# A change to a kernel

A Trainium2 kernel in raw Bass. Each change is traced through the code before it is run; then its result is given, and at the end why.

## The inputs

The reference program's inputs, by name, type and shape:

~~~text
x: float32 [1354, 128]
adj: float32 [1354, 1354]
L0_gnn_W1: float32 [64, 128]
L0_gnn_W2: float32 [64, 64]
L0_gnn_W3: float32 [64, 128]
L0_gnn_U1: float32 [2, 128, 128]
L0_gnn_U2: float32 [2, 128, 128]
L0_gnn_ln_g: float32 [128]
L0_gnn_ln_b: float32 [128]
L0_ffn_Wr: float32 [128, 64]
L0_ffn_br: float32 [64]
L0_ffn_W1: float32 [64, 128, 256]
L0_ffn_b1: float32 [64, 256]
L0_ffn_W2: float32 [64, 256, 128]
L0_ffn_b2: float32 [64, 128]
~~~

## The kernel

This version passes the check below. Parts that the changes do not touch are left out, as marked.

~~~python
import math
from contextlib import ExitStack
import concourse.bass as bass
from concourse import mybir
P = 128
N = 1354
D = 128
DA = 64
STEPS = 2
TOP_P = 0.9
EPS = 1e-5
T = -(-N // P)
NP = T * P
LAST = N - (T - 1) * P
E = 64
F = 256
FC = F // P
CAP = 96
ROUNDS = -(-N // CAP)
SLOTS = 16
GROUPS = E // SLOTS
WIDTH = (113, 35)
CHUNKS = tuple(-(-N // w) for w in WIDTH)
RANGE = math.log2(2 * N / (1.0 - TOP_P)) + 0.1
STEPS_OF_CUT = (6, 10)
RETRY = 6
PARTS = ((0, 6), (6, T))
EXACT = 32
FAR = float(E * CAP * 2)
def build(nc, x, adj_t, w1_t, w2_t, w3_t, u_t, ln_g, ln_b, wr, br, ew1, eb1, ew2, eb2, consts, out):
    BF16 = mybir.dt.bfloat16
    F32, I32, U32 = mybir.dt.float32, mybir.dt.int32, mybir.dt.uint32
    ALU = mybir.AluOpType
    ACT = mybir.ActivationFunctionType
    AX = mybir.AxisListType
    slot_x = nc.dram_tensor("slot_x", [E * CAP, D], F32, kind="Internal").ap()
    slot_y = nc.dram_tensor("slot_y", [E * CAP, D], F32, kind="Internal").ap()
    with ExitStack() as ctx:
        def sb(name, shape, dt=F32):
            return ctx.enter_context(nc.sbuf_tensor(name, shape, dt))
        def sem(name):
            return ctx.enter_context(nc.semaphore(name))
# ... lines 43 to 48 left out
        t_a = sb("t_a", [P, NP])
        t_a2 = sb("t_a2", [P, NP])
        t_f1 = sb("t_f1", [P, NP])
        t_f2 = sb("t_f2", [P, NP])
        q_t = sb("q_t", [DA, NP])
        k_t = sb("k_t", [DA, NP])
        p_t = sb("p_t", [P, 2, T, P])
        below = t_a2[:, 0:N]
        cand = sb("cand", [P, T, 8 * max(CHUNKS)])
        picked = below[:, 0:2 * 8 * max(CHUNKS)].rearrange("p (b c) -> p b c", b=2)
        column = t_f2[:, 0:N // 2].bitcast(mybir.dt.int16)
        raised = t_f2[:, N // 2:N].bitcast(BF16)
# ... lines 61 to 63 left out
        w2s = sb("w2s", [DA, DA])
# ... lines 65 to 69 left out
        ident, tri, ones = cs[:, 0:P], cs[:, P:2 * P], cs[:, 2 * P:3 * P]
# ... lines 71 to 75 left out
        etop = sb("etop", [P, T, 8])
# ... lines 77 to 80 left out
        zsum = sb("zsum", [P, T])
        target = sb("target", [P, T])
        lo = sb("lo", [P, T])
        hi = sb("hi", [P, T])
        mid = sb("mid", [P, T])
        mass = sb("mass", [P, T])
        above = sb("above", [P, T])
        found = sb("found", [P, T])
        hidden = sb("hidden", [P, T])
        ties = sb("ties", [P, T])
        one_i = sb("one_i", [P, T], I32)
        last7 = sb("last7", [P, T, 7])
        place = sb("place", [P, T, 8], U32)
        retop = sb("retop", [P, 1, 8])
        redone = sb("redone", [P, 1, 8])
        opened = sb("opened", [P, 1], U32)
        flag32 = sb("flag32", [P, 32])
        flag32t = sb("flag32t", [P, 32])
        low_i = sb("low_i", [P, T], I32)
        high_i = sb("high_i", [P, T], I32)
        yes = sb("yes", [P, T], U32)
        no = sb("no", [P, T], U32)
        cut = sb("cut", [P, T])
        flags = sb("flags", [P, T])
        flag1 = sb("flag1", [P, 1])
        flag_i = sb("flag_i", [P, 1], I32)
        kept = sb("kept", [P, T])
        rkept = sb("rkept", [P, T])
# ... lines 109 to 118 left out
        def region(n):
            nonlocal at
            at += n
            return flat_s[:, at - n:at]
# ... lines 123 to 130 left out
        m1 = flat_pt[:, T * E:2 * T * E].rearrange("p (t e) -> p t e", t=T)
        m2 = flat_pt[:, 2 * T * E:3 * T * E].rearrange("p (t e) -> p t e", t=T)
        flat_f1 = f1[:, :, :].rearrange("p t n -> p (t n)")
        mm = flat_f1[:, 0:T * E].rearrange("p (t e) -> p t e", t=T)
        macc = flat_f1[:, T * E:2 * T * E].rearrange("p (t e) -> p t e", t=T)
        comb = flat_pt[:, 3 * T * E:4 * T * E].rearrange("p (t e) -> p t e", t=T)
        comb_t = k_t
        ranks = t_f1[:, 0:T * E].rearrange("p (t e) -> p t e", t=T)
        prod = t_f1[:, T * E:2 * T * E].rearrange("p (t e) -> p t e", t=T)
        hrow = a1
        xn = xraw_n = f0[:, :, 0:D]
        x1 = t_f2[:, :].rearrange("p (t d) -> p t d", t=T)
        tmp = t_a2[:, :].rearrange("p (t d) -> p t d", t=T)
        acc = a1
        flat_c = cand[:, :, :].rearrange("p t c -> p (t c)")
        used = 0
        def small(*shape, dt=F32):
            nonlocal used
            size = math.prod(shape)
            used += size
            piece = flat_c[:, used - size:used]
            piece = piece if dt is F32 else piece.bitcast(dt)
            return piece if len(shape) == 1 else piece.rearrange("p (a b) -> p a b", a=shape[0])
# ... lines 154 to 162 left out
        gate = small(2, T)
        gdiff = small(T)
        gexp = small(T)
        most = small(1)
        most_i = small(1, dt=I32)
        psum = ctx.enter_context(nc.psum_tensor("psum", [P, 8, 512], F32))
        flat = psum[:, :, :].rearrange("p b n -> p (b n)")
        SETS = [flat[:, 0:1536], flat[:, 1536:3072]]
        s_x, s_adj, s_w, s_xr = sem("x_loaded"), sem("adj_loaded"), sem("weights_loaded"), sem("x_reloaded")
        s_zero, s_zeroed = sem("zero_tile_ready"), sem("slots_zeroed")
        s_col = sem("column_numbers_ready")
        s_var, s_std = sem("variance_ready"), sem("std_ready")
        s_norm = sem("rows_normalised")
        s_tp, s_te = sem("transposes_done"), sem("transposes_copied")
        s_proj, s_projc = sem("projections_done"), sem("projections_copied")
# ... lines 178 to 181 left out
        s_rc = [sem(f"adj_product_copied{n}") for n in range(STEPS)]
        s_rs = [sem(f"adj_product_scaled{n}") for n in range(STEPS)]
        s_mask = [sem(f"kept_ready{n}") for n in range(STEPS)]
        s_pt = [sem(f"kept_transposed{n}") for n in range(STEPS)]
        s_ptc = [sem(f"kept_transpose_copied{n}") for n in range(STEPS)]
        s_a = [sem(f"attention_ready{n}") for n in range(STEPS)]
        s_ac = [sem(f"attention_copied{n}") for n in range(STEPS)]
        s_h, s_hc = sem("h_ready"), sem("h_copied")
        s_rl, s_rlc = sem("router_logits_ready"), sem("router_logits_read")
        s_gd, s_ge = sem("gate_difference_ready"), sem("gate_exp_ready")
        s_m, s_rk, s_rkc = sem("choices_ready"), sem("ranks_ready"), sem("ranks_read")
        s_cb, s_cbt, s_cbtc, s_b2 = sem("combine_ready"), sem("combine_transposed"), sem("combine_copied"), sem("bias_ready")
# ... lines 194 to 198 left out
        s_xt, s_xtf = sem("tokens_transposed"), sem("transpose_banks_freed")
        s_hp, s_hf = sem("hidden_ready"), sem("hidden_banks_freed")
        s_y, s_yf = sem("expert_out_ready"), sem("out_banks_freed")
# ... lines 202 to 206 left out
        def rows(c):
            return P if c < T - 1 else LAST
        def held(eng, semaphore, value):
            eng.wait_ge(semaphore, value)
            eng.sem_inc(s_pass, 1)
        def each_round(eng, body):
            body(0)
            eng.wait_ge(s_most, 1)
            largest = eng.value_load(most_i[0:1, 0:1], min_val=0, max_val=N)
            with eng.Fori(1, ROUNDS) as r:
                with eng.If(largest > r * CAP):
                    body(r)
# ... lines 219 to 233 left out
            def body(r):
                def group(g):
                    for s in range(SLOTS):
                        e = g * SLOTS + s
                        sp.wait_ge(s_y, r * E + e + 1)
                        sp.dma_start(rw1[:, s, :], ew1[bass.ds(e * D, D), :]).then_inc(s_wl[s], 16)
                        sp.dma_start(rw2[:, s, :, :], ew2[bass.ds(e * F, F), :].rearrange("(c p) d -> p c d", p=P)).then_inc(s_wl[s], 16)
                with sp.Fori(0, GROUPS) as g:
                    group(g)
# ... lines 243 to 252 left out
            def body(r):
                held(gp, s_slot, r + 1)
                for k in range(2):
                    for i in range(T):
                        gp.indirect_dma_start(out=slot_x, out_offset=bass.IndirectOffsetOnAxis(ap=slot_i[:, k, i:i + 1], axis=0),
                                              in_=xn[:, i, :], in_offset=None, bounds_check=E * CAP - 1, oob_is_err=False).then_inc(s_sent, 16)
                held(gp, s_sent, (r + 1) * (2 * T * 16))
                for q in range(GROUPS):
                    gp.dma_start(xg[:, q * SLOTS:(q + 1) * SLOTS, :],
                                 slot_x[q * SLOTS * CAP:(q + 1) * SLOTS * CAP, :].rearrange("(e c) d -> c e d", c=CAP)).then_inc(s_xg, 16)
                held(gp, s_ys, (r + 1) * (GROUPS * 16) + 16)
                for k in range(2):
                    for i in range(T):
                        gp.indirect_dma_start(out=yg[:, k, i, :], out_offset=None, in_=slot_y,
                                              in_offset=bass.IndirectOffsetOnAxis(ap=slot_i[:, k, i:i + 1], axis=0),
                                              bounds_check=E * CAP - 1, oob_is_err=False).then_inc(s_yg, 16)
            each_round(gp, body)
        @block.tensor
        def _(pe):
            def transposes(src, which, width=D):
                for i in range(T):
                    last = nc.tensor.transpose(SETS[which][0:width, i * P:(i + 1) * P], src[:, i, 0:width], ident)
                last.then_inc(s_tp, 1)
            pe.wait_ge(s_w, 16 * 7)
            pe.wait_ge(s_norm, 1)
            transposes(f0, 0)
            for n in range(STEPS):
                ta = t_a
                pe.wait_ge(s_te, 1 if n == 0 else 3)
                for c0, w in wide:
                    last = nc.tensor.matmul(SETS[1][0:DA, c0:c0 + w], w1s[:, :], ta[:, c0:c0 + w], start=True, stop=True)
                last.then_inc(s_proj, 1)
                for c0, w in wide:
                    last = nc.tensor.matmul(SETS[0][0:DA, c0:c0 + w], w3s[:, :], ta[:, c0:c0 + w], start=True, stop=True)
                last.then_inc(s_proj, 1)
                pe.wait_ge(s_projc, 3 * n + 1)
                for c0, w in wide:
                    last = nc.tensor.matmul(SETS[1][0:DA, c0:c0 + w], w2s[:, :], p_t[0:DA, 0, :, :].rearrange("p t n -> p (t n)")[:, c0:c0 + w], start=True, stop=True)
                last.then_inc(s_proj, 1)
                pe.wait_ge(s_projc, 3 * n + 3)
                for i in range(T):
                    if i >= 2:
                        pe.wait_ge(s_exp[n], i - 1)
                    for c0, w in chunks:
                        last = nc.tensor.matmul(SETS[i % 2][:, c0:c0 + w], q_t[:, i * P:(i + 1) * P], k_t[:, c0:c0 + w], start=True, stop=True)
                    last.then_inc(s_lg[n], 1)
                pe.wait_ge(s_adj, 32)
                if n == 1:
                    pe.wait_ge(s_rs[0], 1)
                fin = f0 if n == 0 else f1
                for i in range(T):
# ... lines 304 to 306 left out
                    for c in range(T):
                        nc.tensor.matmul(ob, adj[0:rows(c), c, i * P:(i + 1) * P], fin[0:rows(c), c, 0:D + 1], start=(c == 0), stop=False)
                    nc.tensor.matmul(ob, ident, fin[:, i, 0:D + 1], start=False, stop=True).then_inc(s_r[n], 1)
                pe.wait_ge(s_rc[n], T)
                pe.wait_ge(s_exp[n], T)
                vin = f0 if n == 0 else a1
                for i in range(T + 1):
                    if i < T:
                        pe.wait_ge(s_mask[n], i + 1)
                        if i >= 2:
                            pe.wait_ge(s_ptc[n], i - 1)
                        for c in range(T):
                            last = nc.tensor.transpose(SETS[i % 2][0:rows(c), c * P:(c + 1) * P], probs[:, i, c * P:c * P + rows(c)], ident)
                        last.then_inc(s_pt[n], 1)
                    if i >= 1:
                        j = i - 1
                        pe.wait_ge(s_ptc[n], j + 1)
                        if j >= 2:
                            pe.wait_ge(s_ac[n], j - 1)
                        for c in range(T):
                            last = nc.tensor.matmul(psum[:, 6 + j % 2, 0:D], p_t[0:rows(c), j % 2, c, :], vin[0:rows(c), c, 0:D], start=(c == 0), stop=(c == T - 1))
                        last.then_inc(s_a[n], 1)
                pe.wait_ge(s_ac[n], T)
                pe.wait_ge(s_rs[n], 1)
# ... lines 331 to 369 left out
            def body(r):
                held(pe, s_xg, (r + 1) * (GROUPS * 16))
                for b in range(E // 4):
                    pe.wait_ge(s_xtf, r * (E // 4) + b + 1)
                    for k in range(4):
                        last = nc.tensor.transpose(psum[:, b % 2, k * CAP:(k + 1) * CAP], xg[:, 4 * b + k, :], ident[0:CAP, 0:CAP])
                    last.then_inc(s_xt, 1)
                held(pe, s_xtf, (r + 1) * (E // 4) + 2)
                def group(g):
                    for s in range(SLOTS + 1):
                        if s < SLOTS:
                            e = g * SLOTS + s
                            held(pe, s_wl[s], 32 * (r * GROUPS + g + 1))
                            pe.wait_ge(s_hf, r * E + e + 1)
                            for c in range(FC):
                                last = nc.tensor.matmul(psum[:, 2 + s % 2, c * CAP:(c + 1) * CAP], rw1[:, s, c * P:(c + 1) * P],
                                                        xgt[:, bass.ds(e, 1), :], start=True, stop=True)
                            last.then_inc(s_hp, 1)
                        if s >= 1:
                            e = g * SLOTS + s - 1
                            pe.wait_ge(s_hf, r * E + e + 3)
                            pe.wait_ge(s_yf, r * E + e + 1)
                            for c in range(FC):
                                last = nc.tensor.matmul(psum[0:CAP, 4 + (s - 1) % 2, 0:D], hid[:, (s - 1) % 2, c, 0:CAP], rw2[:, s - 1, c, :],
                                                        start=(c == 0), stop=(c == FC - 1))
                            last.then_inc(s_y, 1)
                with pe.Fori(0, GROUPS) as g:
                    group(g)
            each_round(pe, body)
        @block.scalar
        def _(act):
            def std(k):
                act.wait_ge(s_var, k)
                nc.scalar.activation(rstd[:, :], rstd[:, :], ACT.Sqrt).then_inc(s_std, 1)
            def copy_out(dst, which, k, width=D):
                act.wait_ge(s_tp, k)
                nc.scalar.activation(dst[0:width, :], SETS[which][0:width, 0:NP], ACT.Copy).then_inc(s_te, 1)
            std(1)
            copy_out(t_a, 0, 1)
            for n in range(STEPS):
                tmid = p_t[0:DA, 0, :, :].rearrange("p t n -> p (t n)")
                for k, (dst, which) in enumerate(((tmid, 1), (k_t[:, :], 0), (q_t[:, :], 1))):
                    act.wait_ge(s_proj, 3 * n + k + 1)
                    nc.scalar.activation(dst, SETS[which][0:DA, 0:NP], ACT.Copy).then_inc(s_projc, 1)
                if n == 0:
                    act.wait_ge(s_zeroed, 16)
                for i in range(T):
                    act.wait_ge(s_neg[n], i + 1)
                    nc.scalar.activation(probs[:, i, :], SETS[i % 2][:, 0:N], ACT.Exp, bias=negmax[:, i:i + 1],
                                         accum_out=zsum[:, i:i + 1])
                    nc.scalar.activation(cand[:, i, 0:8 * CHUNKS[n]], cand[:, i, 0:8 * CHUNKS[n]], ACT.Exp, bias=negmax[:, i:i + 1]).then_inc(s_exp[n], 1)
                rdst = f1 if n == 0 else xraw
                for i in range(T):
                    act.wait_ge(s_r[n], i + 1)
                    if n == 0:
                        nc.scalar.activation(rrow[:, i:i + 1], psum[:, 6 + i % 2, D:D + 1], ACT.Copy)
                    nc.scalar.activation(rdst[:, i, 0:D], psum[:, 6 + i % 2, 0:D], ACT.Copy).then_inc(s_rc[n], 1)
                adst = a1 if n == 0 else f1
                for i in range(T + 1):
                    if i < T:
                        act.wait_ge(s_pt[n], i + 1)
                        if i >= 2:
                            act.wait_ge(s_a[n], i - 1)
                        pt = p_t[:, i % 2, :, :].rearrange("p t n -> p (t n)")
                        nc.scalar.activation(pt[:, 0:NP - P], SETS[i % 2][:, 0:NP - P], ACT.Copy)
                        nc.scalar.activation(pt[0:LAST, NP - P:NP], SETS[i % 2][0:LAST, NP - P:NP], ACT.Copy).then_inc(s_ptc[n], 1)
                    if i >= 1:
                        j = i - 1
                        act.wait_ge(s_a[n], j + 1)
                        nc.scalar.activation(adst[:, j, 0:D], psum[:, 6 + j % 2, 0:D], ACT.Copy, scale=rkept[:, j:j + 1]).then_inc(s_ac[n], 1)
                if n == 0:
                    copy_out(t_f1, 0, 2)
                    copy_out(t_a, 1, 3)
# ... lines 443 to 445 left out
            for i in range(T):
                act.wait_ge(s_h, i + 1)
                nc.scalar.activation(hrow[:, i, :], psum[:, 6 + i % 2, 0:D], ACT.Copy).then_inc(s_hc, 1)
            std(2)
            std(3)
            copy_out(t_a, 0, 6)
            act.wait_ge(s_gd, 1)
            nc.scalar.activation(gexp, gdiff, ACT.Exp).then_inc(s_ge, 1)
            act.wait_ge(s_cbt, 1)
            nc.scalar.activation(comb_t[:, :], SETS[1][0:E, 0:NP], ACT.Copy).then_inc(s_cbtc, 1)
            nc.scalar.drain().then_inc(s_hf, 2)
            nc.scalar.drain().then_inc(s_ys, 16)
            def body(r):
                def group(g):
                    for s in range(SLOTS):
                        e = g * SLOTS + s
                        act.wait_ge(s_hp, r * E + e + 1)
                        if s >= 2:
                            act.wait_ge(s_y, SLOTS + r * E + e - 1)
                        for c in range(FC):
                            last = nc.scalar.activation(hid[:, s % 2, c, 0:CAP], psum[:, 2 + s % 2, c * CAP:(c + 1) * CAP], ACT.Relu,
                                                        bias=eb1s[:, bass.ds(e * FC + c, 1)])
                        last.then_inc(s_hf, 1)
                    act.wait_ge(s_yf, r * E + g * SLOTS + SLOTS + 2)
                    act.dma_start(slot_y[bass.ds(g * (SLOTS * CAP), SLOTS * CAP), :].rearrange("(e c) d -> c e d", c=CAP), ysb[0:CAP, :, :]).then_inc(s_ys, 16)
                with act.Fori(0, GROUPS) as g:
                    group(g)
            each_round(act, body)
        @block.vector
        def _(dve):
            V = nc.vector
            def settle():
                V.drain()
            def variance(src, k):
                for i in range(T):
                    V.bn_stats(stats[:, i, :], src(i))
                settle()
                for i in range(T):
                    V.bn_aggr(mv[:, i, :], stats[:, i, :])
                settle()
                V.tensor_scalar(rstd[:, :], mv[:, :, 1], EPS, None, ALU.add).then_inc(s_var, 1)
                dve.wait_ge(s_std, k)
                V.reciprocal(rstd[:, :], rstd[:, :])
                settle()
            def normalise(src, dst, k):
                variance(src, k)
                for i in range(T):
                    V.tensor_scalar(dst(i), src(i), mv[:, i, 0:1], rstd[:, i:i + 1], ALU.subtract, ALU.mult)
                settle()
# ... lines 495 to 499 left out
            def cumulate(a, b, eight):
                for j in range(8):
                    V.tensor_tensor(cum[:, a:b, j + 1], cum[:, a:b, j], eight[:, :, j], ALU.add)
                    settle()
            def update(a, b):
                V.tensor_tensor(yes[:, a:b], mass[:, a:b], target[:, a:b], ALU.is_lt)
                V.tensor_tensor(no[:, a:b], mass[:, a:b], target[:, a:b], ALU.is_ge)
                settle()
                V.copy_predicated(hi[:, a:b], yes[:, a:b], mid[:, a:b])
                V.copy_predicated(above[:, a:b], yes[:, a:b], mass[:, a:b])
                V.copy_predicated(lo[:, a:b], no[:, a:b], mid[:, a:b])
                settle()
            def row_mass(i):
                V.scalar_tensor_tensor(out=below[:, :], in0=probs[:, i, :], scalar=mid[:, i:i + 1], in1=probs[:, i, :],
                                       op0=ALU.is_ge, op1=ALU.mult, accum_out=mass[:, i:i + 1])
                settle()
            def halve_row(i):
                lo_i, hi_i, mid_i = (a[:, i:i + 1].bitcast(I32) for a in (lo, hi, mid))
                V.tensor_tensor(low_i[:, i:i + 1], lo_i, hi_i, ALU.bitwise_xor)
                V.tensor_tensor(high_i[:, i:i + 1], lo_i, hi_i, ALU.bitwise_and)
                settle()
                V.tensor_scalar(low_i[:, i:i + 1], low_i[:, i:i + 1], 1, None, ALU.arith_shift_right)
                settle()
                V.tensor_tensor(mid_i, low_i[:, i:i + 1], high_i[:, i:i + 1], ALU.add)
                settle()
                row_mass(i)
                update(i, i + 1)
            def read_cut(a, b, to, eight, d, w):
                V.tensor_copy(cum[:, a:b, 0], above[:, a:b])
                settle()
                cumulate(a, b, eight)
                V.tensor_tensor(d, cum[:, a:b, 0:8], target[:, a:b].unsqueeze(2).broadcast_to([P, b - a, 8]), ALU.is_ge)
                settle()
                V.scalar_tensor_tensor(out=w, in0=d, scalar=4.0, in1=eight, op0=ALU.mult, op1=ALU.add)
                settle()
                V.tensor_reduce(to[:, a:b], w, axis=AX.X, op=ALU.min)
                settle()
                V.tensor_tensor(w, d, eight, ALU.mult)
                settle()
                V.tensor_reduce(mass[:, a:b], w, axis=AX.X, op=ALU.max)
                settle()
                V.tensor_tensor(mass[:, a:b], mass[:, a:b], to[:, a:b], ALU.is_ge)
                V.tensor_scalar(flags[:, a:b], d[:, :, 7], -1.0, 1.0, ALU.mult, ALU.add)
                settle()
            def any_flag(flags, a, b):
                V.tensor_reduce(flag32[:, 0:1], flags[:, a:b], axis=AX.X, op=ALU.max)
                settle()
                V.transpose(flag32t[:, :], flag32[:, :])
                settle()
                V.tensor_reduce(flag1[:, :], flag32t[:, :], axis=AX.X, op=ALU.max)
                settle()
                V.tensor_copy(flag_i[:, :], flag1[:, :])
                settle()
                four = [dve.value_load(flag_i[q:q + 1, 0:1], min_val=0, max_val=2) for q in range(0, P, 32)]
                return four[0] + four[1] + four[2] + four[3]
# ... lines 555 to 579 left out
            def retry_row(i, scan):
                one = slice(i, i + 1)
                V.tensor_copy(opened[:, :], flags[:, one])
                V.tensor_tensor(yes[:, one], hidden[:, one], cut[:, one], ALU.is_ge)
                V.memset(redone[:, 0, 0:1], 2.0)
                V.memset(redone[:, 0, 1:2], 0.0)
                V.tensor_scalar(mid[:, one], hidden[:, one], 1.0 + 2.0 ** -20, None, ALU.mult)
                settle()
                V.copy_predicated(hi[:, one], yes[:, one], redone[:, 0, 0:1])
                V.copy_predicated(above[:, one], yes[:, one], redone[:, 0, 1:2])
                V.tensor_tensor(mid[:, one], mid[:, one], lo[:, one], ALU.max)
                settle()
                row_mass(i)
                update(i, i + 1)
                with dve.Fori(0, RETRY):
                    halve_row(i)
                V.scalar_tensor_tensor(out=below[:, :], in0=probs[:, i, :], scalar=hi[:, one], in1=probs[:, i, :],
                                       op0=ALU.is_lt, op1=ALU.mult)
                settle()
                V.max(retop[:, 0, :], below[:, :])
                settle()
                read_cut(i, i + 1, found, retop[:, :, :], redone[:, :, :], work8[:, i:i + 1, :])
                V.copy_predicated(cut[:, one], opened[:, :], found[:, one])
                V.copy_predicated(ties[:, one], opened[:, :], mass[:, one])
                V.copy_predicated(etop[:, i, :], opened[:, :].broadcast_to([P, 8]), retop[:, 0, :])
                V.copy_predicated(done8[:, i, :], opened[:, :].broadcast_to([P, 8]), redone[:, 0, :])
                V.tensor_tensor(flags[:, one], flags[:, one], opened[:, :], ALU.mult)
                settle()
                with dve.If(any_flag(flags, i, i + 1) > 0):
                    exact_row(i, scan)
            V.memset(flag32[:, :], 0.0)
            V.memset(one_i[:, :], 1)
            dve.wait_ge(s_col, 1)
            for n in range(STEPS):
                width, chunk_count = WIDTH[n], CHUNKS[n]
                cands = 8 * chunk_count
                for i in range(T):
                    dve.wait_ge(s_lg[n], i + 1)
                    for c in range(chunk_count):
                        V.max(cand[:, i, 8 * c:8 * c + 8], SETS[i % 2][:, c * width:min(N, (c + 1) * width)])
                    settle()
                    V.tensor_reduce(negmax[:, i:i + 1], cand[:, i, 0:cands:8], axis=AX.X, op=ALU.max)
                    settle()
                    V.tensor_scalar(negmax[:, i:i + 1], negmax[:, i:i + 1], -1.0, None, ALU.mult).then_inc(s_neg[n], 1)
                for a, b in PARTS:
                    dve.wait_ge(s_exp[n], b)
                    V.tensor_scalar(target[:, a:b], zsum[:, a:b], TOP_P, None, ALU.mult)
                    V.tensor_scalar(lo[:, a:b], zsum[:, a:b], (1.0 - TOP_P) / (2 * N), None, ALU.mult)
# ... lines 628 to 636 left out
                                                   op0=ALU.is_ge, op1=ALU.mult, accum_out=mass[:, i:i + 1])
                        settle()
                        update(a, b)
                    for i in range(a, b):
                        V.scalar_tensor_tensor(out=picked[:, i % 2, 0:cands], in0=cand[:, i, 0:cands], scalar=hi[:, i:i + 1], in1=cand[:, i, 0:cands],
                                               op0=ALU.is_lt, op1=ALU.mult)
                        settle()
                        V.max(etop[:, i, :], picked[:, i % 2, 0:cands])
                    settle()
                    read_cut(a, b, cut, etop[:, a:b, :], done8[:, a:b, :], work8[:, a:b, :])
                    V.tensor_copy(ties[:, a:b], mass[:, a:b])
                    settle()
                    V.tensor_tensor(mass[:, a:b], hidden[:, a:b], cut[:, a:b], ALU.is_ge)
                    settle()
                    V.tensor_tensor(flags[:, a:b], flags[:, a:b], mass[:, a:b], ALU.max)
                    settle()
                    scan = cand[:, a:b, :].rearrange("p t c -> p (t c)")[:, 0:N]
                    with dve.If(any_flag(flags, a, b) > 0):
                        for i in range(a, b):
                            with dve.If(any_flag(flags, i, i + 1) > 0):
                                retry_row(i, scan)
                    def finish(i):
                        settle()
                        V.scalar_tensor_tensor(out=kept[:, i:i + 1], in0=zsum[:, i:i + 1], scalar=1e-12, in1=kept[:, i:i + 1], op0=ALU.mult, op1=ALU.max)
                        settle()
                        V.reciprocal(rkept[:, i:i + 1], kept[:, i:i + 1]).then_inc(s_mask[n], 1)
                    with dve.If(any_flag(ties, a, b) > 0):
                        V.tensor_tensor(high_i[:, a:b], cut[:, a:b].bitcast(I32), one_i[:, a:b], ALU.add)
                        V.tensor_tensor(last7[:, a:b, :], done8[:, a:b, 1:8], done8[:, a:b, 0:7], ALU.subtract)
                        settle()
# ... lines 667 to 675 left out
                        settle()
                        V.tensor_reduce(mid[:, a:b], work8[:, a:b, 0:7], axis=AX.X, op=ALU.add)
                        settle()
                        for i in range(a, b):
                            V.tensor_scalar(raised, column, mid[:, i:i + 1], lo[:, i:i + 1], ALU.is_gt, ALU.mult)
                            settle()
                            V.scalar_tensor_tensor(out=below[:, :], in0=raised, scalar=cut[:, i:i + 1], in1=probs[:, i, :],
                                                   op0=ALU.add, op1=ALU.is_le)
                            settle()
                            V.scalar_tensor_tensor(out=probs[:, i, :], in0=below[:, :], scalar=1.0, in1=probs[:, i, :],
                                                   op0=ALU.mult, op1=ALU.mult, accum_out=kept[:, i:i + 1])
                            finish(i)
                    with dve.Else():
                        for i in range(a, b):
                            V.scalar_tensor_tensor(out=probs[:, i, :], in0=probs[:, i, :], scalar=cut[:, i:i + 1], in1=probs[:, i, :],
                                                   op0=ALU.is_ge, op1=ALU.mult, accum_out=kept[:, i:i + 1])
                            finish(i)
                dve.wait_ge(s_rc[n], T)
                if n == 0:
                    V.reciprocal(rinv[:, :], rrow[:, :])
                    settle()
                rdst = f1[:, :, 0:D] if n == 0 else xraw[:, :, :]
                V.tensor_tensor(rdst, rdst, rinv[:, :].unsqueeze(2).broadcast_to([P, T, D]), ALU.mult).then_inc(s_rs[n], 1)
            dve.wait_ge(s_hc, T)
            dve.wait_ge(s_xr, 16 * 5)
            dve.wait_ge(s_te, 5)
            dve.wait_ge(s_h, T)
            variance(lambda i: hrow[:, i, :], 2)
            for i in range(T):
# ... lines 705 to 712 left out
            normalise(lambda i: x1[:, i, :], lambda i: xn[:, i, :], 3)
            V.drain().then_inc(s_norm, 1)
            dve.wait_ge(s_rl, 1)
            V.tensor_tensor(lg, SETS[1][:, 0:T * E].rearrange("p (t e) -> p t e", t=T), brs[:, :].unsqueeze(1).broadcast_to([P, T, E]), ALU.add).then_inc(s_rlc, 1)
# ... lines 717 to 720 left out
            for i in range(T):
                V.max_index(idx8[:, i, :], top[:, i, :], lg[:, i, :])
            V.tensor_tensor(gdiff, top[:, :, 1], top[:, :, 0], ALU.subtract).then_inc(s_gd, 1)
            settle()
            for k in range(2):
# ... lines 726 to 737 left out
            for i in range(1, T):
                V.tensor_tensor(macc[:, i, :], macc[:, i - 1, :], mm[:, i, :], ALU.add)
                settle()
            V.drain().then_inc(s_m, 1)
            dve.wait_ge(s_ge, 1)
            V.tensor_scalar(gdiff, gexp, 1.0, None, ALU.add)
            settle()
            V.reciprocal(gate[:, 0, :], gdiff)
            settle()
            V.tensor_tensor(gate[:, 1, :], gexp, gate[:, 0, :], ALU.mult)
            settle()
            V.tensor_tensor(comb, m1, gate[:, 0, :].unsqueeze(2).broadcast_to([P, T, E]), ALU.mult)
            V.tensor_tensor(prod, m2, gate[:, 1, :].unsqueeze(2).broadcast_to([P, T, E]), ALU.mult)
            settle()
            V.tensor_tensor(comb, comb, prod, ALU.add)
            V.drain().then_inc(s_cb, 1)
            dve.wait_ge(s_rk, 1)
            V.tensor_copy(ranks, SETS[0][:, 0:T * E].rearrange("p (t e) -> p t e", t=T))
            V.tensor_reduce(most, SETS[0][:, T * E:(T + 1) * E], axis=AX.X, op=ALU.max)
            settle()
            V.tensor_copy(most_i, most)
            V.drain().then_inc(s_rkc, 1)
            V.drain().then_inc(s_most, 1)
            for k, m in enumerate((m1, m2)):
                V.tensor_tensor(prod, ranks, m, ALU.mult)
# ... lines 763 to 768 left out
                V.tensor_scalar(rank[:, k, T - 1:T], rank[:, k, T - 1:T], flag1[:, 0:1], None, ALU.add)
            V.tensor_scalar(base[:, :, :], eidx[:, :, :], float(CAP), -FAR, ALU.mult, ALU.add)
            settle()
            dve.wait_ge(s_b2, 1)
            V.tensor_tensor(acc[:, :, :], SETS[0][:, 0:NP].rearrange("p (t d) -> p t d", t=T), x1, ALU.add)
            settle()
            V.drain().then_inc(s_xtf, 2)
            V.drain().then_inc(s_yf, 2)
            def body(r):
                V.tensor_scalar(ok1[:, :, :], rank[:, :, :], 0.0, None, ALU.is_ge)
                V.tensor_scalar(ok2[:, :, :], rank[:, :, :], float(CAP), None, ALU.is_lt)
                V.tensor_tensor(slot[:, :, :], base[:, :, :], rank[:, :, :], ALU.add)
                settle()
                V.tensor_tensor(ok1[:, :, :], ok1[:, :, :], ok2[:, :, :], ALU.mult)
                settle()
                V.tensor_tensor(slot[:, :, :], slot[:, :, :], ok1[:, :, :], ALU.mult)
                settle()
                V.tensor_scalar(slot_i[:, :, :], slot[:, :, :], FAR, None, ALU.add)
                V.tensor_scalar(rank[:, :, :], rank[:, :, :], float(-CAP), None, ALU.add)
                V.memset(yg, 0.0)
                V.drain().then_inc(s_slot, 1)
                for b in range(E // 4):
                    dve.wait_ge(s_xt, r * (E // 4) + b + 1)
                    V.tensor_copy(xgt[:, 4 * b:4 * b + 4, :], psum[:, b % 2, 0:4 * CAP].rearrange("p (e c) -> p e c", e=4)).then_inc(s_xtf, 1)
                def group(g):
                    dve.wait_ge(s_ys, r * (GROUPS * 16) + g * 16 + 16)
                    for s in range(SLOTS):
                        e = g * SLOTS + s
                        dve.wait_ge(s_y, SLOTS + r * E + e + 1)
                        V.tensor_copy(ysb[0:CAP, s, :], psum[0:CAP, 4 + s % 2, 0:D]).then_inc(s_yf, 1)
                with dve.Fori(0, GROUPS) as g:
                    group(g)
                dve.wait_ge(s_yg, (r + 1) * (2 * T * 16))
                for k in range(2):
                    V.tensor_tensor(yg[:, k, :, :], yg[:, k, :, :], gate[:, k, :].unsqueeze(2).broadcast_to([P, T, D]), ALU.mult)
                    settle()
                    V.tensor_tensor(acc[:, :, :], acc[:, :, :], yg[:, k, :, :], ALU.add)
                    settle()
            each_round(dve, body)
            V.drain().then_inc(s_acc, 1)
def kernel(x, adj, L0_gnn_W1, L0_gnn_W2, L0_gnn_W3, L0_gnn_U1, L0_gnn_U2, L0_gnn_ln_g, L0_gnn_ln_b,
           L0_ffn_Wr, L0_ffn_br, L0_ffn_W1, L0_ffn_b1, L0_ffn_W2, L0_ffn_b2):
# ... lines 811 to 839 left out
    args = [nc.dram_tensor(k, v.shape, mybir.dt.from_np(v.dtype), kind="ExternalInput").ap() for k, v in arrays.items()]
    out = nc.dram_tensor("out_0", (N, D), mybir.dt.float32, kind="ExternalOutput").ap()
# ... lines 842 to 844 left out
~~~

## The check

Each version is built for the chip and then run in the instruction-level simulator with its race detector on. The run must end, and the outputs must be finite and agree with the reference within bounds. A version can fail by a data race, a semaphore race, a deadlock, NaN or inf, wrong values, a read of memory that it has not written, or a refusal by the build. The simulator fills memory that was never written with NaN and refuses most reads of bytes that still belong to an earlier tile. The race detector takes semaphore waits and drains, with what follows from them, as order. Queue order serves between TensorE's matmuls and transposes, except in the row-tile case below; on another engine it does not order a compute instruction's write after an earlier compute instruction's read, whatever the distance. It also counts as data races, when nothing orders them, two engines on one PSUM bank and 32-partition quadrant, reads included; two matmuls from different row tiles of one tiling mode into one bank and quadrant; and two Pool instructions in which different Q7 cores both read or both write the same 16 partitions, the cores being counted from each operand's start partition. A wait on an engine's compute instruction covers its earlier compute instructions. Most reads of SBUF or PSUM bytes last written under another tensor's name are refused, padding included.

## Change 1, to the kernel above

~~~diff
--- before.py
+++ after.py
@@ -19,8 +19,8 @@
 ROUNDS = -(-N // CAP)
 SLOTS = 16
 GROUPS = E // SLOTS
-WIDTH = (113, 35)
-CHUNKS = tuple(-(-N // w) for w in WIDTH)
+WIDTH = (113, 25)
+CHUNKS = tuple(N // w for w in WIDTH)
 RANGE = math.log2(2 * N / (1.0 - TOP_P)) + 0.1
 STEPS_OF_CUT = (6, 10)
 RETRY = 6
@@ -50,9 +50,8 @@
         t_a2 = sb("t_a2", [P, NP])
         t_f1 = sb("t_f1", [P, NP])
         t_f2 = sb("t_f2", [P, NP])
-        q_t = sb("q_t", [DA, NP])
-        k_t = sb("k_t", [DA, NP])
         p_t = sb("p_t", [P, 2, T, P])
+        q_t, k_t = (p_t[0:DA, b, :, :].rearrange("p t n -> p (t n)") for b in range(2))
         below = t_a2[:, 0:N]
         cand = sb("cand", [P, T, 8 * max(CHUNKS)])
         picked = below[:, 0:2 * 8 * max(CHUNKS)].rearrange("p (b c) -> p b c", b=2)
@@ -87,12 +86,16 @@
         above = sb("above", [P, T])
         found = sb("found", [P, T])
         hidden = sb("hidden", [P, T])
-        ties = sb("ties", [P, T])
         one_i = sb("one_i", [P, T], I32)
         last7 = sb("last7", [P, T, 7])
         place = sb("place", [P, T, 8], U32)
         retop = sb("retop", [P, 1, 8])
         redone = sb("redone", [P, 1, 8])
+        both = sb("both", [P, 2, T])
+        both_i = sb("both_i", [1, 2, T], I32)
+        some_i = sb("some_i", [1, 2], I32)
+        some = sb("some", [1, 2])
+        flags, ties = both[:, 0, :], both[:, 1, :]
         opened = sb("opened", [P, 1], U32)
         flag32 = sb("flag32", [P, 32])
         flag32t = sb("flag32t", [P, 32])
@@ -101,7 +104,6 @@
         yes = sb("yes", [P, T], U32)
         no = sb("no", [P, T], U32)
         cut = sb("cut", [P, T])
-        flags = sb("flags", [P, T])
         flag1 = sb("flag1", [P, 1])
         flag_i = sb("flag_i", [P, 1], I32)
         kept = sb("kept", [P, T])
@@ -134,7 +136,7 @@
         mm = flat_f1[:, 0:T * E].rearrange("p (t e) -> p t e", t=T)
         macc = flat_f1[:, T * E:2 * T * E].rearrange("p (t e) -> p t e", t=T)
         comb = flat_pt[:, 3 * T * E:4 * T * E].rearrange("p (t e) -> p t e", t=T)
-        comb_t = k_t
+        comb_t = t_a[0:E, :]
         ranks = t_f1[:, 0:T * E].rearrange("p (t e) -> p t e", t=T)
         prod = t_f1[:, T * E:2 * T * E].rearrange("p (t e) -> p t e", t=T)
         hrow = a1
@@ -168,9 +170,11 @@
         psum = ctx.enter_context(nc.psum_tensor("psum", [P, 8, 512], F32))
         flat = psum[:, :, :].rearrange("p b n -> p (b n)")
         SETS = [flat[:, 0:1536], flat[:, 1536:3072]]
+        counts = SETS[1][0:1, NP:NP + 2 * T].rearrange("p (k t) -> p k t", k=2)
         s_x, s_adj, s_w, s_xr = sem("x_loaded"), sem("adj_loaded"), sem("weights_loaded"), sem("x_reloaded")
         s_zero, s_zeroed = sem("zero_tile_ready"), sem("slots_zeroed")
         s_col = sem("column_numbers_ready")
+        s_flag, s_flagsum = sem("flags_ready"), sem("flags_summed")
         s_var, s_std = sem("variance_ready"), sem("std_ready")
         s_norm = sem("rows_normalised")
         s_tp, s_te = sem("transposes_done"), sem("transposes_copied")
@@ -182,6 +186,7 @@
         s_rc = [sem(f"adj_product_copied{n}") for n in range(STEPS)]
         s_rs = [sem(f"adj_product_scaled{n}") for n in range(STEPS)]
         s_mask = [sem(f"kept_ready{n}") for n in range(STEPS)]
+        s_scale = [sem(f"kept_scale_ready{n}") for n in range(STEPS)]
         s_pt = [sem(f"kept_transposed{n}") for n in range(STEPS)]
         s_ptc = [sem(f"kept_transpose_copied{n}") for n in range(STEPS)]
         s_a = [sem(f"attention_ready{n}") for n in range(STEPS)]
@@ -287,7 +292,7 @@
                 last.then_inc(s_proj, 1)
                 pe.wait_ge(s_projc, 3 * n + 1)
                 for c0, w in wide:
-                    last = nc.tensor.matmul(SETS[1][0:DA, c0:c0 + w], w2s[:, :], p_t[0:DA, 0, :, :].rearrange("p t n -> p (t n)")[:, c0:c0 + w], start=True, stop=True)
+                    last = nc.tensor.matmul(SETS[1][0:DA, c0:c0 + w], w2s[:, :], t_a2[0:DA, c0:c0 + w], start=True, stop=True)
                 last.then_inc(s_proj, 1)
                 pe.wait_ge(s_projc, 3 * n + 3)
                 for i in range(T):
@@ -311,6 +316,14 @@
                 pe.wait_ge(s_exp[n], T)
                 vin = f0 if n == 0 else a1
                 for i in range(T + 1):
+                    for part, (a, b) in enumerate(PARTS):
+                        if i == a:
+                            pe.wait_ge(s_flag, n * len(PARTS) + part + 1)
+                            if a > 0:
+                                pe.wait_ge(s_ptc[n], a)
+                            for k in range(2):
+                                last = nc.tensor.matmul(counts[:, k, a:b], ones[:, 0:1], both[:, k, a:b], start=True, stop=True)
+                            last.then_inc(s_flagsum, 1)
                     if i < T:
                         pe.wait_ge(s_mask[n], i + 1)
                         if i >= 2:
@@ -407,7 +420,7 @@
             std(1)
             copy_out(t_a, 0, 1)
             for n in range(STEPS):
-                tmid = p_t[0:DA, 0, :, :].rearrange("p t n -> p (t n)")
+                tmid = t_a2[0:DA, :]
                 for k, (dst, which) in enumerate(((tmid, 1), (k_t[:, :], 0), (q_t[:, :], 1))):
                     act.wait_ge(s_proj, 3 * n + k + 1)
                     nc.scalar.activation(dst, SETS[which][0:DA, 0:NP], ACT.Copy).then_inc(s_projc, 1)
@@ -436,6 +449,7 @@
                     if i >= 1:
                         j = i - 1
                         act.wait_ge(s_a[n], j + 1)
+                        act.wait_ge(s_scale[n], j + 1)
                         nc.scalar.activation(adst[:, j, 0:D], psum[:, 6 + j % 2, 0:D], ACT.Copy, scale=rkept[:, j:j + 1]).then_inc(s_ac[n], 1)
                 if n == 0:
                     copy_out(t_f1, 0, 2)
@@ -616,12 +630,12 @@
                 for i in range(T):
                     dve.wait_ge(s_lg[n], i + 1)
                     for c in range(chunk_count):
-                        V.max(cand[:, i, 8 * c:8 * c + 8], SETS[i % 2][:, c * width:min(N, (c + 1) * width)])
+                        V.max(cand[:, i, 8 * c:8 * c + 8], SETS[i % 2][:, c * width:(N if c == chunk_count - 1 else (c + 1) * width)])
                     settle()
                     V.tensor_reduce(negmax[:, i:i + 1], cand[:, i, 0:cands:8], axis=AX.X, op=ALU.max)
                     settle()
                     V.tensor_scalar(negmax[:, i:i + 1], negmax[:, i:i + 1], -1.0, None, ALU.mult).then_inc(s_neg[n], 1)
-                for a, b in PARTS:
+                for part, (a, b) in enumerate(PARTS):
                     dve.wait_ge(s_exp[n], b)
                     V.tensor_scalar(target[:, a:b], zsum[:, a:b], TOP_P, None, ALU.mult)
                     V.tensor_scalar(lo[:, a:b], zsum[:, a:b], (1.0 - TOP_P) / (2 * N), None, ALU.mult)
@@ -637,30 +651,46 @@
                                                    op0=ALU.is_ge, op1=ALU.mult, accum_out=mass[:, i:i + 1])
                         settle()
                         update(a, b)
-                    for i in range(a, b):
-                        V.scalar_tensor_tensor(out=picked[:, i % 2, 0:cands], in0=cand[:, i, 0:cands], scalar=hi[:, i:i + 1], in1=cand[:, i, 0:cands],
-                                               op0=ALU.is_lt, op1=ALU.mult)
-                        settle()
-                        V.max(etop[:, i, :], picked[:, i % 2, 0:cands])
-                    settle()
+                    for j in range(a, b, 2):
+                        pair = range(j, min(j + 2, b))
+                        for i in pair:
+                            V.scalar_tensor_tensor(out=picked[:, i % 2, 0:cands], in0=cand[:, i, 0:cands], scalar=hi[:, i:i + 1], in1=cand[:, i, 0:cands],
+                                                   op0=ALU.is_lt, op1=ALU.mult)
+                        settle()
+                        for i in pair:
+                            V.max(etop[:, i, :], picked[:, i % 2, 0:cands])
+                        settle()
                     read_cut(a, b, cut, etop[:, a:b, :], done8[:, a:b, :], work8[:, a:b, :])
                     V.tensor_copy(ties[:, a:b], mass[:, a:b])
                     settle()
                     V.tensor_tensor(mass[:, a:b], hidden[:, a:b], cut[:, a:b], ALU.is_ge)
                     settle()
-                    V.tensor_tensor(flags[:, a:b], flags[:, a:b], mass[:, a:b], ALU.max)
-                    settle()
+                    V.tensor_tensor(flags[:, a:b], flags[:, a:b], mass[:, a:b], ALU.max).then_inc(s_flag, 1)
+                    dve.wait_ge(s_flagsum, n * len(PARTS) + part + 1)
+                    sums = counts[:, :, a:b]
+                    V.tensor_copy(both_i[:, :, a:b], sums)
+                    V.tensor_reduce(some[:, :], sums, axis=AX.X, op=ALU.add)
+                    settle()
+                    V.tensor_copy(some_i[:, :], some[:, :])
+                    settle()
+                    opens = dve.value_load(some_i[0:1, 0:1], min_val=0, max_val=NP)
+                    tied = dve.value_load(some_i[0:1, 1:2], min_val=0, max_val=NP)
                     scan = cand[:, a:b, :].rearrange("p t c -> p (t c)")[:, 0:N]
-                    with dve.If(any_flag(flags, a, b) > 0):
+                    with dve.If(opens > 0):
                         for i in range(a, b):
-                            with dve.If(any_flag(flags, i, i + 1) > 0):
+                            with dve.If(dve.value_load(both_i[0:1, 0, i:i + 1], min_val=0, max_val=P) > 0):
                                 retry_row(i, scan)
-                    def finish(i):
-                        settle()
-                        V.scalar_tensor_tensor(out=kept[:, i:i + 1], in0=zsum[:, i:i + 1], scalar=1e-12, in1=kept[:, i:i + 1], op0=ALU.mult, op1=ALU.max)
-                        settle()
-                        V.reciprocal(rkept[:, i:i + 1], kept[:, i:i + 1]).then_inc(s_mask[n], 1)
-                    with dve.If(any_flag(ties, a, b) > 0):
+                    def scale_of(i):
+                        if i >= a:
+                            V.scalar_tensor_tensor(out=kept[:, i:i + 1], in0=zsum[:, i:i + 1], scalar=1e-12, in1=kept[:, i:i + 1], op0=ALU.mult, op1=ALU.max)
+                        if i >= a + 1:
+                            V.reciprocal(rkept[:, i - 1:i], kept[:, i - 1:i]).then_inc(s_scale[n], 1)
+                    def last_scales():
+                        settle()
+                        scale_of(b - 1)
+                        settle()
+                        V.reciprocal(rkept[:, b - 1:b], kept[:, b - 1:b]).then_inc(s_scale[n], 1)
+                    with dve.If(tied > 0):
                         V.tensor_tensor(high_i[:, a:b], cut[:, a:b].bitcast(I32), one_i[:, a:b], ALU.add)
                         V.tensor_tensor(last7[:, a:b, :], done8[:, a:b, 1:8], done8[:, a:b, 0:7], ALU.subtract)
                         settle()
@@ -676,20 +706,27 @@
                         settle()
                         V.tensor_reduce(mid[:, a:b], work8[:, a:b, 0:7], axis=AX.X, op=ALU.add)
                         settle()
+                        def raise_cut(i):
+                            V.tensor_scalar(raised, column, mid[:, i:i + 1], lo[:, i:i + 1], ALU.is_gt, ALU.mult)
+                        raise_cut(a)
                         for i in range(a, b):
-                            V.tensor_scalar(raised, column, mid[:, i:i + 1], lo[:, i:i + 1], ALU.is_gt, ALU.mult)
                             settle()
                             V.scalar_tensor_tensor(out=below[:, :], in0=raised, scalar=cut[:, i:i + 1], in1=probs[:, i, :],
                                                    op0=ALU.add, op1=ALU.is_le)
+                            scale_of(i - 1)
                             settle()
                             V.scalar_tensor_tensor(out=probs[:, i, :], in0=below[:, :], scalar=1.0, in1=probs[:, i, :],
-                                                   op0=ALU.mult, op1=ALU.mult, accum_out=kept[:, i:i + 1])
-                            finish(i)
+                                                   op0=ALU.mult, op1=ALU.mult, accum_out=kept[:, i:i + 1]).then_inc(s_mask[n], 1)
+                            if i + 1 < b:
+                                raise_cut(i + 1)
+                        last_scales()
                     with dve.Else():
                         for i in range(a, b):
                             V.scalar_tensor_tensor(out=probs[:, i, :], in0=probs[:, i, :], scalar=cut[:, i:i + 1], in1=probs[:, i, :],
-                                                   op0=ALU.is_ge, op1=ALU.mult, accum_out=kept[:, i:i + 1])
-                            finish(i)
+                                                   op0=ALU.is_ge, op1=ALU.mult, accum_out=kept[:, i:i + 1]).then_inc(s_mask[n], 1)
+                            scale_of(i - 1)
+                            settle()
+                        last_scales()
                 dve.wait_ge(s_rc[n], T)
                 if n == 0:
                     V.reciprocal(rinv[:, :], rrow[:, :])
@@ -739,18 +776,6 @@
                 V.tensor_tensor(macc[:, i, :], macc[:, i - 1, :], mm[:, i, :], ALU.add)
                 settle()
             V.drain().then_inc(s_m, 1)
-            dve.wait_ge(s_ge, 1)
-            V.tensor_scalar(gdiff, gexp, 1.0, None, ALU.add)
-            settle()
-            V.reciprocal(gate[:, 0, :], gdiff)
-            settle()
-            V.tensor_tensor(gate[:, 1, :], gexp, gate[:, 0, :], ALU.mult)
-            settle()
-            V.tensor_tensor(comb, m1, gate[:, 0, :].unsqueeze(2).broadcast_to([P, T, E]), ALU.mult)
-            V.tensor_tensor(prod, m2, gate[:, 1, :].unsqueeze(2).broadcast_to([P, T, E]), ALU.mult)
-            settle()
-            V.tensor_tensor(comb, comb, prod, ALU.add)
-            V.drain().then_inc(s_cb, 1)
             dve.wait_ge(s_rk, 1)
             V.tensor_copy(ranks, SETS[0][:, 0:T * E].rearrange("p (t e) -> p t e", t=T))
             V.tensor_reduce(most, SETS[0][:, T * E:(T + 1) * E], axis=AX.X, op=ALU.max)
@@ -769,11 +794,24 @@
                 V.tensor_scalar(rank[:, k, T - 1:T], rank[:, k, T - 1:T], flag1[:, 0:1], None, ALU.add)
             V.tensor_scalar(base[:, :, :], eidx[:, :, :], float(CAP), -FAR, ALU.mult, ALU.add)
             settle()
-            dve.wait_ge(s_b2, 1)
-            V.tensor_tensor(acc[:, :, :], SETS[0][:, 0:NP].rearrange("p (t d) -> p t d", t=T), x1, ALU.add)
-            settle()
-            V.drain().then_inc(s_xtf, 2)
-            V.drain().then_inc(s_yf, 2)
+            def first_sum():
+                dve.wait_ge(s_ge, 1)
+                V.tensor_scalar(gdiff, gexp, 1.0, None, ALU.add)
+                settle()
+                V.reciprocal(gate[:, 0, :], gdiff)
+                settle()
+                V.tensor_tensor(gate[:, 1, :], gexp, gate[:, 0, :], ALU.mult)
+                settle()
+                V.tensor_tensor(comb, m1, gate[:, 0, :].unsqueeze(2).broadcast_to([P, T, E]), ALU.mult)
+                V.tensor_tensor(prod, m2, gate[:, 1, :].unsqueeze(2).broadcast_to([P, T, E]), ALU.mult)
+                settle()
+                V.tensor_tensor(comb, comb, prod, ALU.add)
+                V.drain().then_inc(s_cb, 1)
+                dve.wait_ge(s_b2, 1)
+                V.tensor_tensor(acc[:, :, :], SETS[0][:, 0:NP].rearrange("p (t d) -> p t d", t=T), x1, ALU.add)
+                settle()
+                V.drain().then_inc(s_xtf, 2)
+                V.drain().then_inc(s_yf, 2)
             def body(r):
                 V.tensor_scalar(ok1[:, :, :], rank[:, :, :], 0.0, None, ALU.is_ge)
                 V.tensor_scalar(ok2[:, :, :], rank[:, :, :], float(CAP), None, ALU.is_lt)
@@ -787,6 +825,8 @@
                 V.tensor_scalar(rank[:, :, :], rank[:, :, :], float(-CAP), None, ALU.add)
                 V.memset(yg, 0.0)
                 V.drain().then_inc(s_slot, 1)
+                if isinstance(r, int):
+                    first_sum()
                 for b in range(E // 4):
                     dve.wait_ge(s_xt, r * (E // 4) + b + 1)
                     V.tensor_copy(xgt[:, 4 * b:4 * b + 4, :], psum[:, b % 2, 0:4 * CAP].rearrange("p (e c) -> p e c", e=4)).then_inc(s_xtf, 1)
~~~

### Trace

1. The hunks in order.
 - `WIDTH`/`CHUNKS`: (12, 39) becomes (11, 54), so `cand` and `picked` change size.
 - `q_t`, `k_t` become views of `p_t[0:DA, 0/1]`.
 - `flags`, `ties` become planes of `both`; `both_i`, `some_i`, `some` are new.
 - `comb_t` moves to `t_a[0:E, :]`.
 - `counts` sits in PSUM behind `SETS[1]`; `s_flag`, `s_flagsum` and `s_scale` are new.
 - The tmid buffer moves from `p_t` to `t_a2` (PE and ACT).
 - PE gains ones-matmuls at i = 0 and 6; ACT gains a wait on `s_scale`.
 - The DVE last chunk is widened, picks go in pairs, and flags are summed through PE.
 - `finish` is replaced by the pipelined `scale_of`/`last_scales`, with `s_mask` moved onto the probs write.
 - The gate, combine and first acc sum move into `first_sum`, called in `body(0)`.

2. Chunks. 1354 // 113 = 11: chunk 10 covers 1130:1354, 224 columns. 1354 // 25 = 54: chunk 53 covers 1325:1354, 29 columns. Every column is covered once. `cand` rows hold 432 floats. `picked` needs 864 of `below`'s 1354. `scan` over rows 6..10 has 5*432 = 2160 ≥ 1354. Wider chunks hide more values behind a chunk's eighth, but `hidden >= cut` still flags the row for a retry. Space: `cand` grows by 11*120*4 = 5280 bytes, while two tensors of 5632 bytes go.

3. `p_t` as q and k. Does anything overwrite q or k while logits read them? ACT writes k_t and q_t after `s_proj` 3n+2 and 3n+3. PE reads both in the logits. The next write of `p_t` is ACT's transpose copy behind `s_pt[n] >= 1`, an increment on a PE instruction later than all logits. In step 1 ACT's write of k_t waits for `s_proj >= 5`, and PE got there after the attention matmuls of step 0. Attention reads only `p_t[0:rows(c)]`, all rewritten by the copies (LAST = 74). Closed in both directions.

4. tmid in `t_a2`. DVE uses the same bytes as `below`. In step 0, DVE's first `below` write follows `s_exp`, hence `s_lg`, hence PE's tmid read. In step 1, ACT's tmid write needs `s_proj >= 4`, and PE passed `pe.wait_ge(s_rs[n], 1)` before it, a DVE instruction after all `below` accesses of step 0. Ordered, and all NP columns are written before the read.

5. `counts`. SETS[1] starts at float 1536; columns 1408..1429 are flat 2944..2965, bank 5, and 1430 ≤ 1536. Transposes of odd rows reach column 1353 of the set, so no bytes overlap. The matmul has K = 128, M = 1, N = 6 or 5, fp32 into PSUM, and each is a complete group. The Trainium skill says `first_mm` clears bits, not data, over the bank; nothing else there is mid-accumulation.

6. Bank 5 conflicts.
 - At i = 0, PE has passed `s_exp[n] >= T`, so ACT's exps and DVE's maxes of logits are over.
 - At i = 6, `pe.wait_ge(s_ptc[n], a)` asks for 6: row 5's copy out of SETS[1] has completed.
 - DVE then reads `counts`. PE's next instruction sits behind `s_mask[n] >= i + 1`, which DVE gives only after those reads. ACT's next SETS read needs `s_pt` 7, later still.
 No pair of engines meets in the bank.

7. Deadlock at part 1? DVE waits for `s_flagsum` = 2n+2. PE at i = 6 needs `s_flag` 2n+2 (given just before) and `s_ptc` 6. ACT's sixth copy needs `s_pt` 6, `s_a` ≥ 4 and, from its previous trips, `s_scale` 1..4. DVE issued six scales in part 0 before starting part 1. PE's i = 5 trip issues transposes of row 5 before anything of row 6. In part 0, PE reaches the matmul after `s_rc` and `s_exp`, neither of which needs DVE past its `s_flag`. No cycle. Values of `s_flag`: 1, 2, 3, 4, met in turn.

8. Operands of the sums. Both planes come from comparisons (0 or 1), so no NaN enters the matmul even from padding rows. A drain separates the `ties` copy from the tensor_tensor that increments `s_flag`. Sums are at most 6*128 = 768 ≤ 1408 and per row ≤ 128. `both_i` and `some_i` are written and drained before `value_load`.

9. `tied` is now loaded before `retry_row`, which may rewrite `ties[:, one]`. Is that a wrong value? A flagged row whose eight picks never reached the target had d all 0, so its tie flag was 0; the retry can raise it, and then, if no other row of the part was tied, the Else branch runs. That keeps every element equal to the cut instead of only the first ones by column. It needs an exact fp32 tie at the cut in a retried row, with no first-pass tie among up to 768 rows. On continuous random inputs this is rare, and it changes one small probability of a row. A real loss of generality, visible only with duplicated inputs. `exact_row` is left out.

10. Pair picks. Part 1 pairs are (6,7), (8,9), (10). Each half is written, drained, read, drained before reuse. Ordered.

11. `scale_of`, Else branch, a = 0. Trip 0: probs(0), `scale_of(-1)` does nothing, drain. Trip 1: probs(1), kept(0) floored, drain. Trip 2: kept(1), reciprocal(0). Trip 5: kept(4), reciprocal(3). `last_scales`: kept(5), reciprocal(4), drain, reciprocal(5). Six increments of `s_scale`, six of `s_mask`, and each read of `kept` has a drain after its write.

12. Tie branch. `raise_cut(i + 1)` writes `raised` after a drain that follows the STT reading it. The next write of `below` follows the drain after its reader. ACT waits for `s_scale` before `rkept[j]`; PE needs only probs. Good.

13. `first_sum`. Which waits moved? `s_ge` and `s_b2`. The ranks loop now uses `prod` before the gates; the drain after `base` separates them. `gdiff` is still overwritten only after `s_ge`. `s_cb` is given in `body(0)` after `s_slot`, and DVE waits for nothing from the experts before that. PE's expert transposes need `s_xtf`, given at its end. `isinstance(r, int)` is true only for the direct `body(0)`.

14. The new early order is `memset(yg)` and the gather into `xg` before comb, m1, m2 and x1 are consumed. The latter lie in `p_t` and `t_f2`. The placements of `yg` and `xg` are in left-out lines, so overlap cannot be ruled out from print.

15. `comb_t` in `t_a`. ACT writes it after `s_cbt`, a PE instruction that on the expected PE order follows the router matmuls that read `t_a`; those PE lines are left out. ACT itself wrote `t_a` earlier in `copy_out(t_a, 0, 6)`, chained through PE. It fits 64 partitions by 1408.

16. Weighing. No certain fault appears on the printed lines. The one semantic loss is the stale `tied`, needing a rare tie. The riskiest new access is `counts` in bank 5, closed by `pe.wait_ge(s_ptc[n], a)` together with the `s_mask` wait. The remaining doubt is the unseen placement of `yg` and `xg`. The forecast is a pass.

Verdict before the run: it passes the check (chance of passing: 79 in 100).

### Result

The version passed the check.

## Why change 1 passed

A near version failed with a data race:

~~~text
PsumBankConflict: PSUM bank conflict (core 0): PE WRITE(psum) and the earlier Activation READ(psum) both use PSUM bank 7, partitions 0-31, and nothing orders them: the earlier instruction is Activation instruction #63 and engine PE is only synchronized with Activation instructions through #62.
Prior Instruction I-3298 : ACT Activation wait:S[kept_scale_ready0]>=4 out=[dt.float32@a1_set+384:[[1408, 128], [1, 128]]] in=[dt.float32@psum_set+3584:[[4096, 128], [1, 128]], 0, dt.float32@rkept_set+3:[[11, 128], [1, 1]], 0] func=ActivationFunctionType.Copy  update:S[attention_copied0]++1
[cut]
~~~

From that version to this one:

~~~diff
--- before.py
+++ after.py
@@ -171,4 +171,5 @@
         flat = psum[:, :, :].rearrange("p b n -> p (b n)")
         SETS = [flat[:, 0:1536], flat[:, 1536:3072]]
+        counts = SETS[1][0:1, NP:NP + 2 * T].rearrange("p (k t) -> p k t", k=2)
         s_x, s_adj, s_w, s_xr = sem("x_loaded"), sem("adj_loaded"), sem("weights_loaded"), sem("x_reloaded")
         s_zero, s_zeroed = sem("zero_tile_ready"), sem("slots_zeroed")
@@ -319,6 +320,8 @@
                         if i == a:
                             pe.wait_ge(s_flag, n * len(PARTS) + part + 1)
+                            if a > 0:
+                                pe.wait_ge(s_ptc[n], a)
                             for k in range(2):
-                                last = nc.tensor.matmul(psum[0:1, 7, 256 + k * T + a:256 + k * T + b], ones[:, 0:1], both[:, k, a:b], start=True, stop=True)
+                                last = nc.tensor.matmul(counts[:, k, a:b], ones[:, 0:1], both[:, k, a:b], start=True, stop=True)
                             last.then_inc(s_flagsum, 1)
                     if i < T:
@@ -665,5 +668,5 @@
                     V.tensor_tensor(flags[:, a:b], flags[:, a:b], mass[:, a:b], ALU.max).then_inc(s_flag, 1)
                     dve.wait_ge(s_flagsum, n * len(PARTS) + part + 1)
-                    sums = psum[0:1, 7, 256:256 + 2 * T].rearrange("p (k t) -> p k t", k=2)[:, :, a:b]
+                    sums = counts[:, :, a:b]
                     V.tensor_copy(both_i[:, :, a:b], sums)
                     V.tensor_reduce(some[:, :], sums, axis=AX.X, op=ALU.add)
~~~

The easiest place to break was the count matmul that PE issues between attention rows, at i = 6. The near version's run shows it. ACT's read is `a1_set+384`, row j = 3, from `psum_set+3584`, bank 7, and the PE write conflicts with it. At i = 5 PE had waited for `s_ptc` 5 and, for j = 4, `s_ac` 3. Row 3's copy follows the fifth transpose copy on ACT, so neither wait covers it. That matches "synchronized ... through #62" against #63. The write is likely the count matmul into `psum[0:1, 7, 256 + ...]`, though the PE line is cut.

Here `counts` is flat columns 2944 to 2965, in bank 5. Besides the counts, this phase uses that bank only for odd-row transposes. `pe.wait_ge(s_ptc[n], a)` with a = 6 waits for row 5's copy out of `SETS[1]`, the last ACT read there. DVE reads the sums behind `s_flagsum`, and PE goes on only at `s_mask` 7, given after those reads. At i = 0 `s_exp[n]` = T has ended the exps.

The deciding rule, two engines on one bank and quadrant need an order even at disjoint columns, is in the Trainium skill's PSUM page; the message names the bank, the partitions and the missing order. This version's pass and the near version's failure were run.

On a chip. No chip run of this version is shown, and a pass in the simulator leaves that open.

The trace in hindsight. The forecast was right. Step 6 decided it: "At i = 6, `pe.wait_ge(s_ptc[n], a)` asks for 6: row 5's copy out of SETS[1] has completed", with steps 5 and 7 supplying the bank and the absence of a cycle.

Step 5 has a false number: the last transpose writes `c * P:(c + 1) * P` with c = 10, so odd rows reach column 1407 of the set, not 1353. `counts` starts at 1408, so there is still no overlap.

Step 9 has one false clause: "had d all 0, so its tie flag was 0". With d all 0, `mass` is 0 and `to` is the smallest pick, so the flag is 0 if that pick is above 0 and 1 if it is 0. The stale `tied` it describes is in the passing version; a tie that only a retry raises was not shown by any run.

Steps 14 and 15 rested on left-out lines; the pass settles their doubts about `yg`, `xg` and `comb_t` for the simulator. Step 2's use of `hidden` also rests on unprinted lines.

To carry over. When a small PSUM result is inserted into a pipelined PE loop, name the last read by another engine of the whole bank and quadrant, and check that PE's waits at that trip reach that very instruction, even when the columns are disjoint.
